# A change to a kernel

A Trainium2 kernel in raw Bass. Each change is traced through the code before it is run; then its result is given, and at the end why.

## The inputs

From the reference program:

~~~python
kernel_name = 'mk_audio_tower_d2_tok_audfeat768_r4_f1310f'
~~~

The reference program's inputs, by name, type and shape:

~~~text
x: float32 [16, 512, 192]
L0_tok_w_qkv: float32 [576, 192]
L0_tok_b_qkv: float32 [576]
L0_tok_w_proj: float32 [192, 192]
L0_tok_b_proj: float32 [192]
L0_attn_qkv_w: float32 [576, 192]
L0_attn_qkv_b: float32 [576]
L0_attn_qkv_B: float32 [576, 192]
L0_attn_proj_w: float32 [192, 192]
L0_attn_proj_b: float32 [192]
L0_attn_proj_B: float32 [192, 192]
L0_ffn_ln1_g: float32 [192]
L0_ffn_ln1_b: float32 [192]
L0_ffn_qkv_w: float32 [192, 576]
L0_ffn_proj_w: float32 [192, 192]
L0_ffn_proj_b: float32 [192]
L0_ffn_ln2_g: float32 [192]
L0_ffn_ln2_b: float32 [192]
L0_ffn_gate_w: float32 [192, 8]
L0_ffn_gate_b: float32 [8]
L0_ffn_w1: float32 [8, 192, 768]
L0_ffn_b1: float32 [8, 768]
L0_ffn_w2: float32 [8, 768, 192]
L0_ffn_b2: float32 [8, 192]
L1_attn_w_qkv: float32 [576, 192]
L1_attn_w_proj: float32 [192, 192]
L1_attn_b_proj: float32 [192]
L1_ffn_w1: float32 [768, 192]
L1_ffn_b1: float32 [768]
L1_ffn_w2: float32 [192, 768]
L1_ffn_b2: float32 [192]
~~~

## The kernel

This version passes the check below. Parts that the changes do not touch are left out, as marked.

~~~python
from contextlib import ExitStack
import numpy as np
import concourse.bass as bass
from concourse import mybir
from concourse.alu_op_type import AluOpType as ALU
ACT = mybir.ActivationFunctionType
F32 = mybir.dt.float32
BF16 = mybir.dt.bfloat16
I32 = mybir.dt.int32
U32 = mybir.dt.uint32
X = mybir.AxisListType.X
P = 128
B = 16
N_IN = 512
C = 192
HEADS = 12
HD = C // HEADS
STRIDE = 4
# ... lines 19 to 21 left out
GROUPS = 3
# ... lines 23 to 26 left out
TG = 512
# ... lines 28 to 30 left out
OT_REG = 0.1
SINKHORN_ITERS = 10
DIAG_VAL = 1000.0
Q_EPS = 1e-8
# ... lines 35 to 58 left out
OFFSET = {}
# ... lines 60 to 64 left out
def build(nc, x, packed, w1, w2, out):
    with ExitStack() as ctx:
# ... lines 67 to 69 left out
        def shared(name):
            part, _, stage = name.partition("_")
# ... lines 72 to 76 left out
        def after(name, n):
            return sem(name), n + B * shared(name)[1]
        def sem(name):
            name = shared(name)[0]
            if name not in sems:
                sems[name] = ctx.enter_context(nc.semaphore(name))
            return sems[name]
        ps = [ctx.enter_context(nc.psum_tensor(f"ps{s}", [P, 4, 512], F32)) for s in range(STREAMS)]
        consts = sb("consts", [P, PACKED])
        def const(name):
            at, rows, cols = OFFSET[name]
# ... lines 88 to 91 left out
        identb = sb("identb", [P, P], BF16)
        diag_off = sb("diag_off", [P, GROUPS, P], BF16)
        diag_one = sb("diag_one", [P, P])
# ... lines 95 to 118 left out
        neg_reg = sb("neg_reg", [P, 1])
# ... lines 120 to 127 left out
        bufs = []
# ... lines 129 to 178 left out
        def dve_stats(dve, part, s, n, keep):
            b = bufs[s]
            nc.vector.bn_stats(b.stats[:, 0:6], b.t1).then_inc(sem(f"{part}_stats"), 1)
            nc.vector.tensor_copy(keep, b.t1).then_inc(sem(f"{part}_kept"), 1)
            dve.wait_ge(*after(f"{part}_stats", n))
            nc.vector.tensor_scalar(allstats[:, bass.ds(n - 1, 1), :].rearrange("p o c -> p (o c)"),
                                    b.stats[:, 0:6], 1.0, None, ALU.mult).then_inc(sem(f"{part}_mv"), 1)
        def rsqrt_steps(y, v, t):
            yield lambda: nc.vector.tensor_scalar(y.bitcast(I32), v.bitcast(I32), -0.5, 1597463007.0,
                                                  ALU.mult, ALU.add)
            for _ in range(3):
                yield lambda: nc.vector.tensor_tensor(t, y, y, ALU.mult)
                yield lambda: nc.vector.scalar_tensor_tensor(out=t, in0=t, scalar=-0.5, in1=v, op0=ALU.mult,
                                                             op1=ALU.mult)
                yield lambda: nc.vector.scalar_tensor_tensor(out=y, in0=t, scalar=1.5, in1=y, op0=ALU.add,
                                                             op1=ALU.mult)
        def dve_normalize(dve, pre, s, n, src, dst):
            nc.vector.tensor_scalar(dst, src, meanvar[:, bass.ds(n - 1, 1), 0:1].rearrange("p o c -> p (o c)"),
                                    rstd[:, bass.ds(n - 1, 1)], ALU.subtract, ALU.mult).then_inc(
                                        sem(f"{pre}_xn"), 1)
        def pe_turn(pe, wait, done, s, n, src, bank):
            pe.wait_ge(*after(wait, n))
            for c in range(2):
                last = nc.tensor.transpose(ps[s][0:HC, bank, c * P:(c + 1) * P],
                                           src[:, c * HC:(c + 1) * HC], ident[:, :])
            last.then_inc(sem(done), 1)
        def act_turned(act, wait, done, s, n, dst, bank, gain=None, bias=None):
            act.wait_ge(*after(wait, n))
            if gain is None:
                nc.scalar.activation(dst, ps[s][0:HC, bank, 0:2 * P].rearrange("p (c n) -> p c n", c=2),
                                     ACT.Copy).then_inc(sem(done), 1)
                return
            for c in range(2):
                last = nc.scalar.activation(dst[:, c, :], ps[s][0:HC, bank, c * P:(c + 1) * P], ACT.Identity,
                                            bias=bias[:, c:c + 1], scale=gain[:, c:c + 1])
            last.then_inc(sem(done), 1)
        def at_pe_qkv(pe, pre, s, n, w):
            pe.wait_ge(*after(f"{pre}_xT", n))
            xT = bufs[s].xT
            for c in range(2):
                nc.tensor.matmul(ps[s][:, 0, 0:2 * C], xT[:, c, 0:P], w[:, c, 0:2 * C],
                                 start=(c == 0), stop=(c == 1))
            for c in range(2):
                last = nc.tensor.matmul(ps[s][:, 1, 0:C], xT[:, c, 0:P], w[:, c, 2 * C:3 * C],
                                        start=(c == 0), stop=(c == 1))
            last.then_inc(sem(f"{pre}_qkv"), 1)
        def dve_split_v(dve, pre, s, n):
            b = bufs[s]
            nc.vector.tensor_copy(b.v_hi, b.v_ext[:, 0:HEADS, :]).then_inc(sem(f"{pre}_vhi"), 1)
            dve.wait_ge(*after(f"{pre}_vhi", n))
            nc.vector.tensor_tensor(b.v_lo, b.v_ext[:, 0:HEADS, :], b.v_hi, ALU.subtract)
        def at_dve_qkv(dve, pre, s, n, bias):
            b = bufs[s]
            dve.wait_ge(*after(f"{pre}_qkv", n))
            qk = ps[s][:, 0, 0:2 * C].rearrange("p (h d) -> p h d", d=HD)
            v = ps[s][:, 1, 0:C].rearrange("p (h d) -> p h d", d=HD)
            if bias is None:
                nc.vector.tensor_copy(b.qk_pad[:, 0:2 * HEADS, 0:HD], qk)
                last = nc.vector.tensor_copy(b.v_ext[:, 0:HEADS, 0:HD], v)
            else:
                bv = bias.rearrange("p (h d) -> p h d", d=HD)
                nc.vector.tensor_tensor(b.qk_pad[:, 0:2 * HEADS, 0:HD], qk, bv[:, 0:2 * HEADS, :], ALU.add)
                last = nc.vector.tensor_tensor(b.v_ext[:, 0:HEADS, 0:HD], v, bv[:, 2 * HEADS:, :], ALU.add)
# ... lines 242 to 244 left out
        def at_pe_turn_qk(pe, pre, s, n):
            pe.wait_ge(*after(f"{pre}_pad", n))
            b = bufs[s]
            for g in range(2 * GROUPS):
# ... lines 249 to 251 left out
        def at_act_qk(act, pre, s, n):
            b = bufs[s]
            act.wait_ge(*after(f"{pre}_qkturned", n))
            flat = ps[s][:, 0:2, :].rearrange("p b n -> p (b n)")
            nc.scalar.activation(b.kT[:, :, 0, :], flat[:, GROUPS * P:2 * GROUPS * P].rearrange(
                "p (g n) -> p g n", g=GROUPS), ACT.Copy)
            nc.scalar.activation(b.qT, flat[:, 0:GROUPS * P].rearrange("p (g n) -> p g n", g=GROUPS),
# ... lines 259 to 264 stand in the diff
        def score_view(s):
            return ps[s][:, :, 0:GROUPS * P].rearrange("p j (g k) -> p j g k", g=GROUPS)
        def at_pe_scores(pe, pre, s, n):
            b = bufs[s]
            pe.wait_ge(*after(f"{pre}_qkT", n))
            for h in HEAD_ORDER:
                g, r = h // 4, 32 * (h % 4)
                last = nc.tensor.matmul(ps[s][:, h % 4, g * P:(g + 1) * P], b.qT[r:r + HD, g, :],
                                        b.kT[r:r + HD, g, 0, :], start=True, stop=True)
            last.then_inc(sem(f"{pre}_scores"), 1)
        def dve_softmax_shift(dve, wait, pre, s, n, sc, a, g, keys):
            b = bufs[s]
            dve.wait_ge(*after(wait, n))
            for k in range(a):
                last = nc.vector.tensor_reduce(b.mx[:, k * g:(k + 1) * g], sc[:, k], X, ALU.max)
# ... lines 280 to 282 left out
            for k in range(a):
                last = nc.vector.tensor_tensor(p4[:, k], sc[:, k],
                                               b.mx[:, k * g:(k + 1) * g].unsqueeze(2).to_broadcast([P, g, keys]),
                                               ALU.subtract)
            last.then_inc(sem(f"{pre}_shifted"), 1)
        def act_exp(act, pre, s, n):
            act.wait_ge(*after(f"{pre}_shifted", n))
            nc.scalar.activation(bufs[s].p, bufs[s].p, ACT.Exp, scale=SCALE).then_inc(sem(f"{pre}_probs"), 1)
# ... lines 291 to 296 left out
        def act_probs(act, pre, s, n):
            act.wait_ge(*after(f"{pre}_pturned", n))
            nc.scalar.activation(bufs[s].pT[:, 0:8 * P],
                                 ps[s][:, 0:2, :].rearrange("p b n -> p (b n)"),
                                 ACT.Copy).then_inc(sem(f"{pre}_pT_a"), 1)
        def dve_probs(dve, pre, s, n):
            dve.wait_ge(*after(f"{pre}_pturned", n))
            nc.vector.tensor_copy(bufs[s].pT[:, 8 * P:12 * P], ps[s][:, 2, :]).then_inc(sem(f"{pre}_pT_b"), 1)
# ... lines 305 to 308 left out
        def at_dve_probs(dve, pre, s, n):
            dve.wait_ge(*after(f"{pre}_pT_hi", n))
            nc.vector.tensor_tensor(bufs[s].pT_lo, ps[s][:, 0:3, :].rearrange("p b n -> p (b n)"),
                                    bufs[s].pT_hi, ALU.subtract).then_inc(sem(f"{pre}_pT_lo"), 1)
# ... lines 313 to 323 left out
        def dve_softmax_norm(dve, pre, s, n, at=0):
# ... lines 325 to 327 left out
            nc.vector.reciprocal(b.rec[:, :], o[:, :, HD]).then_inc(sem(f"{pre}_rec"), 1)
# ... lines 329 to 332 left out
        def pe_project(pe, pre, s, n, w):
            pe.wait_ge(*after(f"{pre}_onT", n))
            for c in range(2):
                last = nc.tensor.matmul(ps[s][:, 1, 0:C], bufs[s].onT[:, c, :], w[:, c, :],
                                        start=(c == 0), stop=(c == 1))
            last.then_inc(sem(f"{pre}_proj"), 1)
# ... lines 339 to 354 left out
        def _(sp):
            sp.dma_start(consts[:, :], packed[:, :]).then_inc(sem("consts_loaded"), 16)
            for s in range(STREAMS):
                sp.dma_start(bufs[s].xT, x[s]).then_inc(sem(f"tok_x{s}"), 16)
# ... lines 359 to 398 left out
        def _(pool):
            nc.gpsimd.memset(ident[:, :], 0.0).then_inc(sem("mask_zero"), 1)
            nc.gpsimd.memset(identb[:, :], 0.0).then_inc(sem("mask_zero"), 1)
            nc.gpsimd.memset(diag_off[:, :, :], 0.0).then_inc(sem("mask_zero"), 1)
            nc.gpsimd.memset(diag_one[:, :], 0.0).then_inc(sem("mask_zero"), 1)
# ... lines 404 to 436 left out
        def _(pe):
# ... lines 438 to 442 left out
            def tok_qk(s, n, dma):
                pe.wait_ge(sem(f"tok_x{s}"), dma)
                xT = bufs[s].xT
                for part in range(2):
                    o = tiles(s, 2 * part, STRIDE)
                    for t in range(STRIDE):
                        for c in range(2):
                            cols = slice(t, N_IN, STRIDE) if part == 0 else slice(t * P, (t + 1) * P)
# ... lines 451 to 453 left out
                    last.then_inc(sem(f"tok_{'qk'[part]}"), 1)
# ... lines 455 to 473 left out
            def tok_scores(s, n, half):
# ... lines 475 to 489 left out
                last.then_inc(sem(f"tok{half}_scores"), 1)
            def tok_pv(s, n, half):
                b = bufs[s]
                pe.wait_ge(*after(f"tok{half}_pT_a", n))
                pe.wait_ge(*after(f"tok{half}_pT_b", n))
                pT = b.pT.rearrange("p (l h n) -> p l h n", l=6, h=2)
# ... lines 496 to 504 left out
                last.then_inc(sem(f"tok{half}_pv" if half == 0 else "tok_pv"), 1)
# ... lines 506 to 517 left out
            for pre, w, pw in (("at", chunks("at_w"), chunks("at_pw")), ("ff", chunks("ff_w"), chunks("ff_pw"))):
                with pe.Fori(0, B - STREAMS + 1, STREAMS) as i:
                    both(lambda s, n: pe_turn(pe, f"{pre}_xn", f"{pre}_xturned", s, n, bufs[s].xn, 0), i + 1)
# ... lines 521 to 525 left out
                    both(lambda s, n: pe_turn(pe, f"{pre}_on", f"{pre}_oturned", s, n, bufs[s].on, 0), i + 1)
                    both(lambda s, n: pe_project(pe, pre, s, n, pw), i + 1)
            with pe.Fori(0, B - STREAMS + 1, STREAMS) as i:
                both(lambda s, n: pe_turn(pe, "ff2_xn", "ff2_xturned", s, n, bufs[s].xn, 0), i + 1)
                def gate(s, n):
                    pe.wait_ge(*after("ff2_xT", n))
                    for c in range(2):
                        last = nc.tensor.matmul(ps[s][:, 1, 0:EXPERTS], bufs[s].xT[:, c, 0:P],
# ... lines 534 to 537 left out
            with pe.Fori(0, B - STREAMS + 1, STREAMS) as i:
# ... lines 539 to 542 left out
                def bias2(s, n):
                    pe.wait_ge(*after("moe_cwT", n))
                    nc.tensor.matmul(ps[s][:, 1, 0:C], bufs[s].onT[0:EXPERTS, 0, :], const("b2"),
# ... lines 546 to 549 left out
            with pe.Fori(0, EXPERTS - 1, 2) as e:
                for k in range(2):
                    pe.wait_ge(sem(f"moe_w1_{k}"), e * 8 + 16)
                    pe.wait_ge(sem(f"moe_w2_{k}"), e * 8 + 16)
                    for g in range(NG):
                        moe_up(pe, e, k, g)
                        if g > 0:
# ... lines 557 to 588 stand in the diff
                if it == 0:
                    pe.wait_ge(*after("l1_kernel_lo", n))
                else:
                    pe.wait_ge(sem("l1_xlo"), halfs(n, it - 1))
                for k in range(HEADS):
                    for part in (b.hi, b.lo):
                        last = nc.tensor.matmul(ps[s][:, 3, SUMS + 2 * k:SUMS + 2 * k + 2],
                                                part[:, k * P:(k + 1) * P], b.x_parts[:, k, :],
                                                start=(part is b.hi), stop=(part is b.lo))
                last.then_inc(sem("l1_sums"), 1)
            def l1_turn_u(s, n):
# ... lines 600 to 608 stand in the diff
            def l1_turn_max(s, n):
                pe.wait_ge(*after("l1_rowmax", n))
                nc.tensor.transpose(ps[s][0:HEADS, 3, 0:P], bufs[s].stats12, ident[:, :]).then_inc(
                    sem("l1_maxturned"), 1)
            def l1_spread_max(s, n):
# ... lines 614 to 660 stand in the diff
            p0 = ps[0]
            pe.wait_ge(sem("q_wmax"), 1)
            for c in range(2):
                last = nc.tensor.transpose(p0[0:HC, 3, c * P:(c + 1) * P], wmax[:, c * HC:(c + 1) * HC], ident[:, :])
            last.then_inc(sem("q_wmaxturned"), 1)
# ... lines 666 to 678 left out
            for c in range(2):
                for m in range(HT):
                    nc.tensor.transpose(tb[0:HC, c, m * P:(m + 1) * P], w1_q[:, m, c * HC:(c + 1) * HC],
                                        identb[:, :])
            for c in range(2):
                for m in range(HT):
                    last = nc.tensor.transpose(tb[:, 2 + m // 3, (m % 3) * C + c * HC:(m % 3) * C + (c + 1) * HC],
                                               w2_q[:, c, m * P:(m + 1) * P], identb[0:HC, 0:HC])
# ... lines 687 to 726 left out
        def _(act):
# ... lines 728 to 739 left out
            for pre in ("at", "ff"):
                with act.Fori(0, B - STREAMS + 1, STREAMS) as i:
                    gain, bias = (const("ln1_g"), const("ln1_b")) if pre == "ff" else (None, None)
                    both(lambda s, n: act_turned(act, f"{pre}_xturned", f"{pre}_xT", s, n,
                                                 bufs[s].xT[:, :, 0:P], 0, gain, bias), i + 1)
# ... lines 745 to 747 left out
                    both(lambda s, n: act_turned(act, f"{pre}_oturned", f"{pre}_onT", s, n, bufs[s].onT, 0), i + 1)
            with act.Fori(0, B - STREAMS + 1, STREAMS) as i:
                both(lambda s, n: act_turned(act, "ff2_xturned", "ff2_xT", s, n, bufs[s].xT[:, :, 0:P], 0,
                                             const("ln2_g"), const("ln2_b")), i + 1)
                def keep(s, n):
                    act.wait_ge(*after("ff2_xT", n))
                    for c in range(2):
                        last = nc.scalar.activation(featT[:, c, bass.ds((i + s) * P, P)],
                                                    bufs[s].xT[:, c, 0:P], ACT.Copy)
# ... lines 757 to 760 left out
            nc.scalar.activation(gw[:, :, 1:2], gw[:, :, 3:4], ACT.Exp).then_inc(sem("moe_gapexp"), 1)
            with act.Fori(0, B - STREAMS + 1, STREAMS) as i:
                def cwT(s, n):
                    act.wait_ge(*after("moe_cwturned", n))
                    nc.scalar.activation(bufs[s].onT[0:EXPERTS, 0, :], ps[s][0:EXPERTS, 0, 0:P],
# ... lines 766 to 768 left out
            with act.Fori(0, EXPERTS - 1, 2) as e:
                for k in range(2):
# ... lines 771 to 773 left out
                    for g in range(NG):
                        act.wait_ge(sem("moe_out"), e * B + k * B + g * 4 + 4)
                        for m in range(HT):
                            act.wait_ge(sem("moe_hidden"), e * (NG * HT) + k * NG * HT + g * HT + m + 1)
                            nc.scalar.activation(he[g % 2][:, m, :], ps[0][:, (g * HT + m) % 4, :], ACT.Gelu,
                                                 bias=b1cur[:, k, m:m + 1]).then_inc(
# ... lines 780 to 795 stand in the diff
                                     ACT.Copy).then_inc(sem("l1_uT"), 1)
            def probs(s, n):
                act.wait_ge(*after("l1_z", n))
                nc.scalar.activation(bufs[s].hi, bufs[s].pT, ACT.Exp).then_inc(sem("l1_probs_hi"), 1)
                act.wait_ge(*after("l1_probs_hi", n))
                nc.scalar.activation(bufs[s].pT, bufs[s].pT, ACT.Exp).then_inc(sem("l1_probs"), 1)
            def l1_stage(post, half, pre):
                if post:
                    uT(*post)
                    probs(*post)
                if pre:
                    act_turned(act, "l1_xturned", "l1_xT", *pre, bufs[pre[0]].xT[:, :, 0:P], 2)
                if post:
# ... lines 809 to 815 stand in the diff
                    act.wait_ge(*after("q_xturned", n))
                    for c in range(2):
                        last = nc.scalar.activation(featT[:, c, bass.ds((i + s) * P, P)],
                                                    ps[s][0:HC, 0, c * P:(c + 1) * P], ACT.Copy)
# ... lines 820 to 822 left out
            for g in range(NG):
                for m in range(HT):
                    k = g * HT + m
                    act.wait_ge(sem("q_up"), k + 1)
                    nc.scalar.activation(gelu_out[:, m, g * TG:(g + 1) * TG], ps[k % 8 // 4][:, k % 4, :],
                                         ACT.Gelu, bias=const("q_b1")[:, m:m + 1],
                                         scale=small[:, 48 + m:49 + m]).then_inc(sem("q_gelu"), 1)
        @block.vector
        def _(dve):
            for s in range(STREAMS):
                nc.vector.memset(bufs[s].qk_pad, 0.0).then_inc(sem("pads_ready"), 1)
                nc.vector.memset(bufs[s].v_ext, 1.0).then_inc(sem("pads_ready"), 1)
            nc.vector.memset(neg_reg[:, :], -1.0 / OT_REG).then_inc(sem("pads_ready"), 1)
# ... lines 836 to 843 left out
            def residual(pre, s, n, h, bias):
                dve.wait_ge(*after(f"{pre}_proj", n))
                nc.vector.tensor_tensor(bufs[s].t1, ps[s][:, 1, 0:C], bias, ALU.add).then_inc(sem(f"{pre}_biased"), 1)
                dve.wait_ge(*after(f"{pre}_biased", n))
                nc.vector.tensor_tensor(bufs[s].t1, h, bufs[s].t1, ALU.add).then_inc(sem(f"{pre}_h"), 1)
            tok_b = const("tok_b")
            def tok_pool(s, n):
                dve.wait_ge(*after("tok_q", n))
                q4 = ps[s][:, 0:2, :].rearrange("p b n -> p (b n)").rearrange("p (t n) -> p n t", t=STRIDE)
                nc.vector.tensor_reduce(bufs[s].xn, q4[:, 0:C, :], X, ALU.max).then_inc(sem("tok_pooled"), 1)
# ... lines 854 to 875 left out
            def tok_qT(s, n):
                dve.wait_ge(*after("tok_turned", n))
                nc.vector.tensor_copy(bufs[s].qT, ps[s][:, 3, 0:GROUPS * P].rearrange(
                    "p (g n) -> p g n", g=GROUPS)).then_inc(sem("tok_qT"), 1)
            with dve.Fori(0, B - STREAMS + 1, STREAMS) as i:
# ... lines 881 to 890 left out
                def tok_out(s, n):
                    dve.wait_ge(*after("tok_proj", n))
                    nc.vector.tensor_tensor(bufs[s].t1, ps[s][:, 1, 0:C], const("tok_pb"), ALU.add).then_inc(sem("tok_h"), 1)
# ... lines 894 to 896 left out
            def rstd_all(part):
                dve.wait_ge(*after(f"{part}_mv", B))
# ... lines 899 to 917 left out
            with dve.Fori(0, B - STREAMS + 1, STREAMS) as i:
                def own_residual(s, n):
                    nc.vector.tensor_scalar(bufs[s].t1, row(n),
                                            meanvar[:, bass.ds(n - 1, 1), 0:1].rearrange("p o c -> p (o c)"),
                                            rstd[:, bass.ds(n - 1, 1)], ALU.subtract, ALU.mult).then_inc(
# ... lines 923 to 927 left out
            with dve.Fori(0, B - STREAMS + 1, STREAMS) as i:
# ... lines 929 to 933 left out
                def ff_out(s, n):
# ... lines 935 to 937 left out
                    nc.vector.tensor_tensor(row(n), row(n), bufs[s].t1, ALU.add).then_inc(sem("ff_sum"), 1)
                both(ff_out, i + 1)
            rstd_all("n3")
            with dve.Fori(0, B - STREAMS + 1, STREAMS) as i:
                both(lambda s, n: dve_normalize(dve, "ff2", s, n, row(n, x3), bufs[s].xn), i + 1)
                def take_logits(s, n):
                    dve.wait_ge(*after("ff_logits", n))
                    nc.vector.tensor_tensor(logits[:, bass.ds(i + s, 1), :].rearrange("p o c -> p (o c)"),
                                            ps[s][:, 1, 0:EXPERTS], const("gate_b"), ALU.add).then_inc(
# ... lines 947 to 967 left out
            link(nc.vector.tensor_tensor(cw[:, :, :], cw[:, :, :], gw[:, :, 2:3].to_broadcast([P, B, EXPERTS]),
                                         ALU.mult))
            link(nc.vector.tensor_tensor(logits[:, :, :], logits[:, :, :],
                                         gw[:, :, 1:2].to_broadcast([P, B, EXPERTS]), ALU.mult))
            nc.vector.tensor_tensor(cw[:, :, :], cw[:, :, :], logits[:, :, :], ALU.add).then_inc(sem("moe_cw"), 1)
            dve.wait_ge(sem("moe_cw"), 1)
            with dve.Fori(0, B - STREAMS + 1, STREAMS) as i:
# ... lines 975 to 979 left out
                def add_bias2(s, n):
                    dve.wait_ge(*after("moe_bias2", n))
                    nc.vector.tensor_tensor(row(n), row(n), ps[s][:, 1, 0:C], ALU.add).then_inc(
# ... lines 983 to 989 left out
            with dve.Fori(0, EXPERTS - 1, 2) as e:
                for k in range(2):
                    nc.vector.tensor_copy(cwcur[:, k, :].unsqueeze(2), cw[:, :, bass.ds(e + k, 1)]).then_inc(
                        sem("moe_cwcur"), 1)
                    dve.wait_ge(sem("moe_cwcur"), e + k + 1)
                    for t in range(B):
                        dve.wait_ge(sem("moe_out"), e * B + k * B + t + 1 + 8)
                        nc.vector.scalar_tensor_tensor(
                            out=hs[:, t, :], in0=ps[1][:, t % 4, 0:C], scalar=cwcur[:, k, t:t + 1],
                            in1=hs[:, t, :], op0=ALU.mult, op1=ALU.add).then_inc(sem("moe_added"), 1)
            dve.wait_ge(sem("moe_added"), EXPERTS * B + 4)
            nc.vector.memset(bufs[0].qk_pad, 0.0)
            nc.vector.memset(bufs[0].v_ext[:, 0:HEADS, :], 1.0)
            for t in range(B):
                nc.vector.bn_stats(allstats[:, t, :], hs[:, t, :]).then_inc(sem("n4_mv"), 1)
            rstd_all("n4")
# ... lines 1006 to 1014 stand in the diff
                                        ALU.add).then_inc(sem("l1_norm2"), 1)
# ... lines 1016 to 1048 stand in the diff
                dve.wait_ge(sem("l1_sums"), half_steps(n, it))
                nc.vector.tensor_reduce(b.n2, ps[s][:, 3, SUMS:SUMS + 2 * HEADS].rearrange(
                    "p (h k) -> p h k", k=2), X, ALU.add).then_inc(sem("l1_summed"), 1)
                dve.wait_ge(sem("l1_summed"), half_steps(n, it))
                if it < 2 * SINKHORN_ITERS - 1:
                    with nc.allow_low_precision(reason="the second part holds what this one leaves"):
                        nc.vector.reciprocal(b.x_parts[:, :, 0], b.n2)
                nc.vector.reciprocal(x, b.n2).then_inc(sem("l1_scaled"), 1)
                dve.wait_ge(sem("l1_scaled"), half_steps(n, it))
                if it < 2 * SINKHORN_ITERS - 1:
                    nc.vector.tensor_tensor(b.x_parts[:, :, 1], x, b.x_parts[:, :, 0],
                                            ALU.subtract).then_inc(sem("l1_xlo"), 1)
            def split_u(s, n):
                b = bufs[s]
                nc.vector.tensor_copy(b.u_parts[:, 0:HEADS], b.rec).then_inc(sem("l1_u0"), 1)
                dve.wait_ge(*after("l1_u0", n))
                nc.vector.tensor_tensor(b.nt, b.rec, b.u_parts[:, 0:HEADS], ALU.subtract).then_inc(
                    sem("l1_ur"), 1)
                dve.wait_ge(*after("l1_ur", n))
                nc.vector.tensor_copy(b.u_parts[:, HEADS:2 * HEADS], b.nt).then_inc(sem("l1_u1"), 1)
# ... lines 1069 to 1084 stand in the diff
                nc.vector.tensor_reduce(b.stats[0:HEADS, 0:1], ps[s][0:HEADS, 3, 0:P], X,
                                        ALU.max).then_inc(sem("l1_headmax"), 1)
                dve.wait_ge(*after("l1_headmax", n))
                nc.vector.reciprocal(b.stats[0:HEADS, 1:2], b.stats[0:HEADS, 0:1]).then_inc(
                    sem("l1_headrec"), 1)
# ... lines 1090 to 1108 stand in the diff
                dve_stats(dve, "n5", s, n, row(n))
            def l1_stage(post, half, pre):
                for it in range(2 * SINKHORN_ITERS):
                    if half:
                        rescale(*half, it)
# ... lines 1114 to 1145 stand in the diff
                both(lambda s, n: dve_normalize(dve, "q", s, n, row(n), bufs[s].xn), i + 1)
                dve.wait_ge(sem("q_featT"), i + STREAMS)
            dve.wait_ge(sem("q_featT"), B)
            A96 = slice(0, HC)
            hi2, lo2, abs2 = small[A96, 0:2], small[A96, 2:4], small[A96, 4:6]
# ... lines 1151 to 1154 left out
            def absmax(dst, src):
                return nc.vector.tensor_reduce(dst, src, X, ALU.max, apply_absolute_value=True)
            nc.vector.tensor_reduce(wmax, w1n.rearrange("p m n -> p n m"), X, ALU.max,
                                    apply_absolute_value=True).then_inc(sem("q_wmax"), 1)
            nc.vector.tensor_reduce(hi2, featT[:, :, :], X, ALU.max)
            link(nc.vector.tensor_reduce(lo2, featT[:, :, :], X, ALU.min))
# ... lines 1161 to 1163 left out
            link(nc.vector.tensor_reduce(wm2, ps[0][A96, 3, 0:2 * P].rearrange("p (c n) -> p c n", c=2), X, ALU.max))
            link(nc.vector.reciprocal(wm2, wm2))
            link(nc.vector.tensor_tensor(wm2, abs2, wm2, ALU.mult))
            for step in rsqrt_steps(abs2, wm2, pw2):
                link(step())
# ... lines 1169 to 1172 left out
            link(nc.vector.tensor_scalar(up2, up2, 1.0, None, ALU.add))
# ... lines 1174 to 1177 left out
            link(nc.vector.reciprocal(rc2, cs2))
# ... lines 1179 to 1183 left out
            def quant_range(pre, rows, at):
# ... lines 1185 to 1191 left out
                sc, lo, hi, rs = (small[:, at + k:at + k + 1] for k in (4, 5, 6, 10))
# ... lines 1193 to 1238 left out
            nc.vector.tensor_reduce(small[:, 30:31], small[:, 64:64 + NG], X, ALU.max).then_inc(sem("q_hmax"), 1)
            dve.wait_ge(sem("q_hmaxturned"), 1)
            nc.vector.tensor_reduce(small[0:1, 31:32], ps[0][0:1, 0, 0:P], X, ALU.max).then_inc(sem("q_hmaxone"), 1)
# ... lines 1242 to 1247 left out
            for g in range(NG):
                part = gelu_out[:, :, g * TG:(g + 1) * TG]
                link(nc.vector.tensor_scalar(part, part, rsh, ROUND, ALU.mult, ALU.add))
                nc.vector.tensor_scalar(hqs[g], part, ROUND, 127.0, ALU.subtract, ALU.min).then_inc(sem("q_hq"), 1)
# ... lines 1252 to 1265 left out
            nc.vector.tensor_tensor(hs[:, :, :], hs[:, :, :], oq, ALU.add).then_inc(sem("result"), 1)
# ... lines 1267 to 1291 left out
    for name, (at, n, cols) in OFFSET.items():
# ... lines 1293 to 1304 left out
~~~

## The check

Each version is built for the chip and then run in the instruction-level simulator with its race detector on. The run must end, and the outputs must be finite and agree with the reference within bounds. A version can fail by a data race, a semaphore race, a deadlock, NaN or inf, wrong values, a read of memory that it has not written, or a refusal by the build. The simulator fills memory that was never written with NaN and refuses most reads of bytes that still belong to an earlier tile. The race detector takes semaphore waits and drains, with what follows from them, as order. Queue order serves between TensorE's matmuls and transposes, except in the row-tile case below; on another engine it does not order a compute instruction's write after an earlier compute instruction's read, whatever the distance. It also counts as data races, when nothing orders them, two engines on one PSUM bank and 32-partition quadrant, reads included; two matmuls from different row tiles of one tiling mode into one bank and quadrant; and two Pool instructions in which different Q7 cores both read or both write the same 16 partitions, the cores being counted from each operand's start partition. A wait on an engine's compute instruction covers its earlier compute instructions. Most reads of SBUF or PSUM bytes last written under another tensor's name are refused, padding included.

## Change 1, to the kernel above

~~~diff
--- before.py
+++ after.py
@@ -259,6 +259,7 @@
                                  ACT.Copy).then_inc(sem(f"{pre}_qkT"), 1)
         HEAD_ORDER = [g * 4 + j for g in range(GROUPS) for j in range(4)]
         SUMS = 400
+        BANK_ORDER = (0, 2, 3, 1)
         TOK_PV = 300
         def place(h):
             return (h % 4) * GROUPS + h // 4
@@ -557,32 +558,30 @@
                             moe_down(pe, e, k, g - 1)
                     moe_down(pe, e, k, NG - 1)
             l1_w, l1_pw = chunks("l1_w"), chunks("l1_pw")
-            def l1_qv(s, n):
-                pe.wait_ge(*after("l1_xT", n))
-                for part in range(2):
-                    for c in range(2):
-                        last = nc.tensor.matmul(ps[s][:, 2, part * C:(part + 1) * C], bufs[s].xT[:, c, 0:P],
-                                                l1_w[:, c, 2 * part * C:(2 * part + 1) * C],
-                                                start=(c == 0), stop=(c == 1))
-                last.then_inc(sem("l1_qv"), 1)
+            def l1_qv(s, n, part, c):
+                if part == 0 and c == 0:
+                    pe.wait_ge(*after("l1_xT", n))
+                last = nc.tensor.matmul(ps[s][:, 2 - part, part * C:(part + 1) * C], bufs[s].xT[:, c, 0:P],
+                                        l1_w[:, c, 2 * part * C:(2 * part + 1) * C],
+                                        start=(c == 0), stop=(c == 1))
+                if c == 1:
+                    last.then_inc(sem("l1_" + "qv"[part]), 1)
             def l1_turn_q(s, n):
                 pe.wait_ge(*after("l1_pad", n))
                 for g in range(GROUPS):
-                    last = nc.tensor.transpose(ps[s][:, 3, g * P:(g + 1) * P],
+                    last = nc.tensor.transpose(ps[s][:, 0, g * P:(g + 1) * P],
                                                bufs[s].qk_pad[:, 4 * g:4 * g + 4, :], ident[:, :])
                 last.then_inc(sem("l1_qturned"), 1)
-            def l1_gram(s, n, j):
-                b = bufs[s]
-                if j == 0:
-                    pe.wait_ge(*after("l1_qT", n))
-                nc.tensor.matmul(ps[s][:, j, 0:GROUPS * P], identb[:, :],
-                                 diag_off[:, :, :].rearrange("p a n -> p (a n)"),
-                                 start=True, stop=False, skip_group_check=True)
-                for g in range(GROUPS):
-                    last = nc.tensor.matmul(ps[s][:, j, g * P:(g + 1) * P], b.qT[32 * j:32 * j + HD, g, :],
-                                            b.qT[32 * j:32 * j + HD, g, :], start=False, stop=True,
-                                            skip_group_check=True)
-                if j == 3:
+            def l1_gram(s, n, j, g):
+                b = bufs[s]
+                if g == 0:
+                    nc.tensor.matmul(ps[s][:, j, 0:GROUPS * P], identb[:, :],
+                                     diag_off[:, :, :].rearrange("p a n -> p (a n)"),
+                                     start=True, stop=False, skip_group_check=True)
+                last = nc.tensor.matmul(ps[s][:, j, g * P:(g + 1) * P], b.qT[32 * j:32 * j + HD, g, :],
+                                        b.qT[32 * j:32 * j + HD, g, :], start=False, stop=True,
+                                        skip_group_check=True)
+                if g == GROUPS - 1:
                     last.then_inc(sem("l1_gram"), 1)
             def l1_half_step(s, n, it):
                 b = bufs[s]
@@ -600,9 +599,10 @@
                 pe.wait_ge(*after("l1_uparts", n))
                 nc.tensor.transpose(ps[s][:, 3, 0:P // 2].bitcast(BF16), bufs[s].u_parts,
                                     identb[:, :]).then_inc(sem("l1_uturned"), 1)
-            def l1_u_rows(s, n):
-                pe.wait_ge(*after("l1_uT", n))
-                for h in range(HEADS):
+            def l1_u_rows(s, n, half):
+                if half == 0:
+                    pe.wait_ge(*after("l1_uT", n))
+                for h in range(8 * half, 8 + 4 * half):
                     last = nc.tensor.matmul(ps[s][:, h // 4, (h % 4) * P:(h % 4 + 1) * P],
                                             pick[:, h, :], bufs[s].uT_parts, start=True, stop=True)
                 last.then_inc(sem("l1_urows"), 1)
@@ -614,47 +614,82 @@
                 pe.wait_ge(*after("l1_maxdiag", n))
                 nc.tensor.matmul(ps[s][:, 3, P:P + HEADS], ones[0:HEADS, :], bufs[s].maxdiag,
                                  start=True, stop=True).then_inc(sem("l1_maxspread"), 1)
-            def l1_pv(s, n):
-                b = bufs[s]
-                pe.wait_ge(*after("l1_probs_lo", n))
+            def l1_pv_diagonal(s, n):
+                nc.tensor.matmul(ps[s][:, 3, 0:HEADS * (HD + 1)], diag_one[:, :], bufs[s].v_ext[:, 0:HEADS, :],
+                                 start=True, stop=False, skip_group_check=True)
+            def l1_pv(s, n, half):
+                b = bufs[s]
                 o = ps[s][:, 3, 0:HEADS * (HD + 1)]
-                nc.tensor.matmul(o, diag_one[:, :], b.v_ext[:, 0:HEADS, :], start=True, stop=False,
-                                 skip_group_check=True)
-                for h in range(HEADS):
+                if half == 0:
+                    pe.wait_ge(*after("l1_probs_lo", n))
+                for h in range(HEADS // 2 * half, HEADS // 2 * (half + 1)):
                     for part in (b.hi, b.lo):
                         for v in (b.v_hi, b.v_lo):
                             last = nc.tensor.matmul(o[:, h * (HD + 1):(h + 1) * (HD + 1)],
                                                     part[:, place(h) * P:(place(h) + 1) * P], v[:, h, :],
                                                     start=False, stop=True, skip_group_check=True)
-                last.then_inc(sem("l1_pv"), 1)
+                if half == 1:
+                    last.then_inc(sem("l1_pv"), 1)
+            def l1_project(s, n, c):
+                if c == 0:
+                    pe.wait_ge(*after("l1_onT", n))
+                last = nc.tensor.matmul(ps[s][:, 1, 0:C], bufs[s].onT[:, c, :], l1_pw[:, c, :],
+                                        start=(c == 0), stop=(c == 1))
+                if c == 1:
+                    last.then_inc(sem("l1_proj"), 1)
             def l1_stage(post, half, pre):
                 for it in range(2 * SINKHORN_ITERS):
                     if half:
                         l1_half_step(*half, it)
+                    if pre and it == 14:
+                        pe.wait_ge(*after("l1_vcopy", pre[1]))
                     if post:
                         if it == 1:
                             l1_turn_u(*post)
-                        if it == 2:
-                            l1_u_rows(*post)
+                        if it in (2, 3):
+                            l1_u_rows(*post, it - 2)
+                        if it == 6:
+                            l1_turn_max(*post)
+                        if it == 7:
+                            l1_spread_max(*post)
+                        if it == 9:
+                            l1_pv_diagonal(*post)
+                        if it in (11, 12):
+                            l1_pv(*post, it - 11)
+                        if it == 13:
+                            pe_turn(pe, "l1_on", "l1_oturned", *post, bufs[post[0]].on, 3)
+                        if it in (14, 15):
+                            l1_project(*post, it - 14)
+                    if pre:
                         if it == 4:
-                            l1_turn_max(*post)
-                        if it == 5:
-                            l1_spread_max(*post)
-                        if it == 8:
-                            l1_pv(*post)
-                        if it == 9:
-                            pe_turn(pe, "l1_on", "l1_oturned", *post, bufs[post[0]].on, 0)
-                        if it == 10:
-                            pe_project(pe, "l1", *post, l1_pw)
-                    if pre:
-                        if it == 5:
                             pe_turn(pe, "l1_xn", "l1_xturned", *pre, bufs[pre[0]].xn, 2)
-                        if it == 6:
-                            l1_qv(*pre)
-                        if it == 12:
+                        if it in (5, 6):
+                            l1_qv(*pre, 0, it - 5)
+                        if it in (8, 10):
+                            l1_qv(*pre, 1, (it - 8) // 2)
+                        if it == 13:
                             l1_turn_q(*pre)
-                        if it in (13, 14, 15, 16):
-                            l1_gram(*pre, it - 13)
+                        if it == 14:
+                            pe.wait_ge(*after("l1_qT", pre[1]))
+                            l1_gram(*pre, 0, 0)
+                            l1_gram(*pre, 0, 1)
+                        if it == 15:
+                            l1_gram(*pre, 0, 2)
+                            l1_gram(*pre, 2, 0)
+                        if it == 16:
+                            l1_gram(*pre, 2, 1)
+                            l1_gram(*pre, 2, 2)
+                        if it == 17:
+                            l1_gram(*pre, 3, 0)
+                            l1_gram(*pre, 3, 1)
+                        if it == 18:
+                            l1_gram(*pre, 3, 2)
+                            if post:
+                                pe.wait_ge(*after("l1_biased", post[1]))
+                            l1_gram(*pre, 1, 0)
+                        if it == 19:
+                            l1_gram(*pre, 1, 1)
+                            l1_gram(*pre, 1, 2)
             sinkhorn_stages(pe, l1_stage)
             with pe.Fori(0, B - STREAMS + 1, STREAMS) as i:
                 both(lambda s, n: pe_turn(pe, "q_xn", "q_xturned", s, n, bufs[s].xn, 0), i + 1)
@@ -780,16 +815,17 @@
                                                      sem("moe_gelu"), 1)
             def qT(s, n):
                 act.wait_ge(*after("l1_qturned", n))
-                nc.scalar.activation(bufs[s].qT, ps[s][:, 3, 0:GROUPS * P].rearrange(
+                nc.scalar.activation(bufs[s].qT, ps[s][:, 0, 0:GROUPS * P].rearrange(
                     "p (g n) -> p g n", g=GROUPS), ACT.Copy).then_inc(sem("l1_qT"), 1)
-            def kernel_exp(s, n):
-                act.wait_ge(*after("l1_gram", n))
-                nc.scalar.activation(bufs[s].hi.rearrange("p (j n) -> p j n", j=4),
-                                     ps[s][:, :, 0:GROUPS * P], ACT.Exp,
-                                     scale=1.0 / OT_REG, bias=neg_reg[:, 0:1])
-                nc.scalar.activation(bufs[s].p.rearrange("p (j n) -> p j n", j=4),
-                                     ps[s][:, :, 0:GROUPS * P], ACT.Exp,
-                                     scale=1.0 / OT_REG, bias=neg_reg[:, 0:1]).then_inc(sem("l1_kernel"), 1)
+            def kernel_exp(s, n, k):
+                b = bufs[s]
+                j = BANK_ORDER[k]
+                act.wait_ge(sem("l1_gram"), n * 4 + (k + 1 - 4))
+                for dst in (b.hi, b.p):
+                    last = nc.scalar.activation(dst[:, j * GROUPS * P:(j + 1) * GROUPS * P],
+                                                ps[s][:, j, 0:GROUPS * P], ACT.Exp,
+                                                scale=1.0 / OT_REG, bias=neg_reg[:, 0:1])
+                last.then_inc(sem("l1_kernel"), 1)
             def uT(s, n):
                 act.wait_ge(*after("l1_uturned", n))
                 nc.scalar.activation(bufs[s].uT_parts, ps[s][0:3 * HEADS, 3, 0:P // 2].bitcast(BF16),
@@ -809,7 +845,8 @@
                     act_turned(act, "l1_oturned", "l1_onT", *post, bufs[post[0]].onT, 0)
                 if pre:
                     qT(*pre)
-                    kernel_exp(*pre)
+                    for k in range(4):
+                        kernel_exp(*pre, k)
             sinkhorn_stages(act, l1_stage)
             with act.Fori(0, B - STREAMS + 1, STREAMS) as i:
                 def keep(s, n):
@@ -1006,9 +1043,9 @@
             def q_squares(s, n):
                 b = bufs[s]
                 q, q2 = b.p[:, 0:C], b.p[:, C:2 * C]
-                dve.wait_ge(*after("l1_qv", n))
-                nc.vector.tensor_copy(q, ps[s][:, 2, 0:C]).then_inc(sem("l1_q"), 1)
                 dve.wait_ge(*after("l1_q", n))
+                nc.vector.tensor_copy(q, ps[s][:, 2, 0:C]).then_inc(sem("l1_qcopy"), 1)
+                dve.wait_ge(*after("l1_qcopy", n))
                 nc.vector.tensor_tensor(q2, q, q, ALU.mult).then_inc(sem("l1_squares"), 1)
                 dve.wait_ge(*after("l1_squares", n))
                 nc.vector.tensor_reduce(b.n2, q2.rearrange("p (h d) -> p h d", d=HD), X,
@@ -1016,33 +1053,39 @@
                 dve.wait_ge(*after("l1_norm2", n))
             def q_newton(s, n, lo, hi):
                 b = bufs[s]
-                for k, step in enumerate(rsqrt_steps(b.sv, b.n2, b.nt)):
+                for k, step in enumerate(rsqrt_steps(b.stats12, b.n2, b.nt)):
                     if lo <= k < hi:
                         step().then_inc(sem("l1_newton"), 1)
                         dve.wait_ge(sem("l1_newton"), n * 10 + (k + 1 - 10))
-            def q_lengths(s, n):
-                b = bufs[s]
-                nc.vector.tensor_tensor(b.sv, b.sv, b.n2, ALU.mult).then_inc(sem("l1_root"), 1)
+            def q_unit(s, n):
+                b = bufs[s]
+                length = b.stats12
+                nc.vector.tensor_tensor(length, length, b.n2, ALU.mult).then_inc(sem("l1_root"), 1)
                 dve.wait_ge(*after("l1_root", n))
-                nc.vector.tensor_scalar(b.sv, b.sv, Q_EPS, None, ALU.add).then_inc(sem("l1_norm"), 1)
+                nc.vector.tensor_scalar(length, length, Q_EPS, None, ALU.add).then_inc(sem("l1_norm"), 1)
                 dve.wait_ge(*after("l1_norm", n))
-                nc.vector.reciprocal(b.sv, b.sv).then_inc(sem("l1_rnorm"), 1)
-            def q_unit(s, n):
-                b = bufs[s]
+                nc.vector.reciprocal(length, length).then_inc(sem("l1_rnorm"), 1)
                 dve.wait_ge(*after("l1_rnorm", n))
                 nc.vector.tensor_tensor(b.qk_pad[:, 0:HEADS, 0:HD], b.p[:, 0:C].rearrange("p (h d) -> p h d", d=HD),
-                                        b.sv.unsqueeze(2).to_broadcast([P, HEADS, HD]), ALU.mult)
+                                        length.unsqueeze(2).to_broadcast([P, HEADS, HD]),
+                                        ALU.mult).then_inc(sem("l1_pad"), 1)
                 nc.vector.memset(b.x_parts[:, :, 0:1], 1.0)
                 nc.vector.memset(b.x_parts[:, :, 1:2], 0.0)
-                nc.vector.tensor_copy(b.v_ext[:, 0:HEADS, 0:HD],
-                                      ps[s][:, 2, C:2 * C].rearrange("p (h d) -> p h d", d=HD)).then_inc(
-                                          sem("l1_pad"), 1)
-                dve.wait_ge(*after("l1_pad", n))
+            def take_v(s, n):
+                dve.wait_ge(*after("l1_v", n))
+                nc.vector.tensor_copy(bufs[s].v_ext[:, 0:HEADS, 0:HD],
+                                      ps[s][:, 1, C:2 * C].rearrange("p (h d) -> p h d", d=HD)).then_inc(
+                                          sem("l1_vcopy"), 1)
+                dve.wait_ge(*after("l1_vcopy", n))
                 dve_split_v(dve, "l1", s, n)
-            def kernel_lo(s, n):
-                b = bufs[s]
-                dve.wait_ge(*after("l1_kernel", n))
-                nc.vector.tensor_tensor(b.lo, b.p, b.hi, ALU.subtract).then_inc(sem("l1_kernel_lo"), 1)
+            def kernel_lo(s, n, k):
+                b = bufs[s]
+                cols = slice(BANK_ORDER[k] * GROUPS * P, (BANK_ORDER[k] + 1) * GROUPS * P)
+                dve.wait_ge(sem("l1_kernel"), n * 4 + (k + 1 - 4))
+                last = nc.vector.tensor_tensor(b.lo[:, cols], b.p[:, cols], b.hi[:, cols], ALU.subtract)
+                if k == 3:
+                    last.then_inc(sem("l1_kernel_lo"), 1)
+            HALF = HEADS // 2 * P
             def rescale(s, n, it):
                 b = bufs[s]
                 x = b.rec if it % 2 == 0 else b.mx
@@ -1069,16 +1112,22 @@
                 dve.wait_ge(*after("l1_u1", n))
                 nc.vector.tensor_tensor(b.u_parts[:, 2 * HEADS:3 * HEADS], b.nt, b.u_parts[:, HEADS:2 * HEADS],
                                         ALU.subtract).then_inc(sem("l1_uparts"), 1)
-            def transport(s, n):
-                b = bufs[s]
-                dve.wait_ge(*after("l1_urows", n))
-                nc.vector.tensor_tensor(b.pT, b.p, ps[s][:, 0:3, :].rearrange("p b n -> p (b n)"),
+            def transport(s, n, half):
+                b = bufs[s]
+                cols = slice(8 * P * half, (8 + 4 * half) * P)
+                dve.wait_ge(*after("l1_urows", 2 * n + (half - 1)))
+                nc.vector.tensor_tensor(b.pT[:, cols], b.p[:, cols],
+                                        ps[s][:, 0:3, :].rearrange("p b n -> p (b n)")[:, cols],
                                         ALU.mult).then_inc(sem("l1_ku"), 1)
-                dve.wait_ge(*after("l1_ku", n))
-                nc.vector.tensor_reduce(b.stats12, b.pT.rearrange("p (h n) -> p h n", h=HEADS), X,
-                                        ALU.max).then_inc(sem("l1_kumax"), 1)
-                dve.wait_ge(*after("l1_kumax", n))
-                nc.vector.tensor_tensor(b.stats12, b.stats12, b.mx, ALU.mult).then_inc(sem("l1_rowmax"), 1)
+            def row_max(s, n, half):
+                b = bufs[s]
+                dve.wait_ge(*after("l1_ku", 2 * n + (half - 1)))
+                nc.vector.tensor_reduce(b.stats12[:, 6 * half:6 * half + 6],
+                                        b.pT[:, half * HALF:(half + 1) * HALF].rearrange("p (h n) -> p h n", n=P),
+                                        X, ALU.max).then_inc(sem("l1_kumax"), 1)
+                if half == 1:
+                    dve.wait_ge(*after("l1_kumax", 2 * n))
+                    nc.vector.tensor_tensor(b.stats12, b.stats12, b.mx, ALU.mult).then_inc(sem("l1_rowmax"), 1)
             def head_max(s, n):
                 b = bufs[s]
                 dve.wait_ge(*after("l1_maxturned", n))
@@ -1090,19 +1139,26 @@
                 dve.wait_ge(*after("l1_headrec", n))
                 nc.vector.tensor_scalar(b.maxdiag, ident[0:HEADS, 0:HEADS], b.stats[0:HEADS, 1:2], SCALE,
                                         ALU.mult, ALU.mult).then_inc(sem("l1_maxdiag"), 1)
-            def scaled_z(s, n):
-                b = bufs[s]
+            def z_rows(s, n):
                 dve.wait_ge(*after("l1_maxspread", n))
-                nc.vector.tensor_tensor(b.sv, b.mx, ps[s][:, 3, P:P + HEADS], ALU.mult).then_inc(
+                nc.vector.tensor_tensor(bufs[s].sv, bufs[s].mx, ps[s][:, 3, P:P + HEADS], ALU.mult).then_inc(
                     sem("l1_sv"), 1)
                 dve.wait_ge(*after("l1_sv", n))
-                pT3 = b.pT.rearrange("p (h n) -> p h n", h=HEADS)
-                nc.vector.tensor_tensor(pT3, pT3, b.sv.unsqueeze(2).to_broadcast([P, HEADS, P]),
-                                        ALU.mult).then_inc(sem("l1_z"), 1)
-            def probs_lo(s, n):
-                b = bufs[s]
-                dve.wait_ge(*after("l1_probs", n))
-                nc.vector.tensor_tensor(b.lo, b.pT, b.hi, ALU.subtract).then_inc(sem("l1_probs_lo"), 1)
+            def scaled_z(s, n, half):
+                b = bufs[s]
+                z = b.pT[:, half * HALF:(half + 1) * HALF].rearrange("p (h n) -> p h n", n=P)
+                last = nc.vector.tensor_tensor(
+                    z, z, b.sv[:, 6 * half:6 * half + 6].unsqueeze(2).to_broadcast([P, 6, P]), ALU.mult)
+                if half == 1:
+                    last.then_inc(sem("l1_z"), 1)
+            def probs_lo(s, n, half):
+                b = bufs[s]
+                cols = slice(half * HALF, (half + 1) * HALF)
+                if half == 0:
+                    dve.wait_ge(*after("l1_probs", n))
+                last = nc.vector.tensor_tensor(b.lo[:, cols], b.pT[:, cols], b.hi[:, cols], ALU.subtract)
+                if half == 1:
+                    last.then_inc(sem("l1_probs_lo"), 1)
             def l1_out(s, n):
                 residual("l1", s, n, row(n), const("l1_pb"))
                 dve.wait_ge(*after("l1_h", n))
@@ -1114,32 +1170,44 @@
                     if post:
                         if it == 0:
                             split_u(*post)
-                        if it == 2:
-                            transport(*post)
-                        if it == 4:
+                        if it in (2, 3):
+                            transport(*post, it - 2)
+                        if it in (4, 5):
+                            row_max(*post, it - 4)
+                        if it == 6:
                             head_max(*post)
-                        if it == 5:
-                            scaled_z(*post)
                         if it == 7:
-                            probs_lo(*post)
-                        if it == 8:
+                            z_rows(*post)
+                        if it in (7, 8):
+                            scaled_z(*post, it - 7)
+                        if it in (10, 11):
+                            probs_lo(*post, it - 10)
+                        if it == 12:
                             dve_softmax_norm(dve, "l1", *post)
-                        if it == 10:
+                        if it == 15:
                             l1_out(*post)
                     if pre:
                         if it == 3:
                             dve_normalize(dve, "l1", *pre, row(pre[1]), bufs[pre[0]].xn)
                         if it == 6:
                             q_squares(*pre)
-                        if it in (7, 8, 9):
-                            q_newton(*pre, 3 * it - 21, 3 * it - 18)
-                        if it == 10:
-                            q_newton(*pre, 9, 10)
-                            q_lengths(*pre)
-                        if it == 11:
+                        if it in (7, 8):
+                            q_newton(*pre, it - 7, it - 6)
+                        if it == 9:
+                            q_newton(*pre, 2, 6)
+                        if it in (10, 11):
+                            q_newton(*pre, 2 * it - 14, 2 * it - 12)
+                        if it == 12:
                             q_unit(*pre)
+                        if it == 13:
+                            take_v(*pre)
+                        if it == 17:
+                            kernel_lo(*pre, 0)
                         if it == 18:
-                            kernel_lo(*pre)
+                            kernel_lo(*pre, 1)
+                        if it == 19:
+                            kernel_lo(*pre, 2)
+                            kernel_lo(*pre, 3)
             sinkhorn_stages(dve, l1_stage)
             rstd_all("n5")
             with dve.Fori(0, B - STREAMS + 1, STREAMS) as i:
~~~

### Trace

1. Hunks in order, without judgement.
- Constants: `BANK_ORDER = (0, 2, 3, 1)`.
- PE `l1_qv`: split by part and c. q goes to bank 2 cols 0:192, v to bank 1 cols 192:384. Semaphores `l1_q`, `l1_v`.
- PE `l1_turn_q`: bank 3 becomes bank 0.
- PE `l1_gram`: split per (j, g), one `l1_gram` increment per bank.
- PE `l1_u_rows`: halves, heads 0..7 (banks 0, 1) and 8..11 (bank 2).
- PE `l1_pv`: diagonal apart, six heads per call, bank 3. `l1_project` is split by c into bank 1 cols 0:192.
- PE `l1_stage`: new schedule. The `on` turn moves from bank 0 to bank 3.
- ACT `qT` reads bank 0. `kernel_exp` runs per bank, `l1_kernel` four per n.
- ACT `l1_stage`: loop over k. The `l1_oturned` line is context.
- DVE: `l1_qcopy`, `stats12` as Newton scratch, `take_v`, `kernel_lo` per bank, `transport`, `row_max`, `scaled_z`, `probs_lo` in halves, new schedule.

2. Who shares a stream? `sinkhorn_stages` is left out. PE uses `ps[s]` for post and pre with `pre[0]`, `post[0]`. With eight banks in `ps` there are two streams, and three pipeline roles one tile apart put post n and pre n+2 on one stream, half on the other. The new `if post: pe.wait_ge(*after("l1_biased", post[1]))` before pre's bank 1 gram agrees with that sharing.

3. Does `l1_u_rows` count right? half 0: range(0, 8); half 1: range(8, 12). Increments per n: 2. `transport` waits `2 * n + (half - 1)`: n=1 gives 1 and 2, n=8 gives 15 and 16, n=16 gives 31 and 32. `l1_ku` and `l1_kumax` have the same form. Columns 0:1024 then 1024:1536 match banks 0, 1 and 2. `row_max` half 0 reads cols 0:768 after transport half 0 (0:1024). Half 1 reads 768:1536 after both, because its wait covers the earlier one. That closes.

4. `l1_gram` order is 0, 2, 3, 1. `kernel_exp` waits `n * 4 + (k + 1 - 4)`: n=1 gives 1..4, n=16 gives 61..64. The bank order matches `BANK_ORDER`. `kernel_lo` uses the same numbers on `l1_kernel`. Each bank's seed matmul has `start=True` on its own bank, and groups 0..2 follow with `start=False`, so their bits stay set.

5. Early bank reuse in pre. At it 4 the `xn` turn writes bank 2. It waits for `l1_xn`, which DVE raises at it 3 after `transport(*post, 1)`; a wait on that instruction covers the earlier bank 2 read. `l1_qv` part 0 waits for `l1_xT`, so ACT has left bank 2. Part 1 at it 8 writes bank 1, whose u rows were read before that same `l1_xn`. These are ordered.

6. `stats12`: pre's Newton writes it from it 7. PE read it in `l1_turn_max` at it 6, and `head_max` at it 6 on DVE waits for `l1_maxturned`. Closed. `v_ext` is overwritten at it 13 after `dve_softmax_norm` at it 12, which belongs to the post tile. Its own wait line is left out, but reading `o` needs `l1_pv`. `project` at it 14 into bank 1 follows `pe.wait_ge(*after("l1_vcopy", pre[1]))`, so v has been read.

7. The attention output turn: which bank does each side name? PE at it 13: `pe_turn(pe, "l1_on", "l1_oturned", *post, bufs[post[0]].on, 3)`, so the transposes write `ps[s][0:96, 3, 0:256]`. ACT: `act_turned(act, "l1_oturned", "l1_onT", *post, bufs[post[0]].onT, 0)`, an unchanged context line, reads `ps[s][0:HC, 0, 0:2 * P]`. The two banks disagree. No other printed PE line puts this turn in bank 0.

8. What is in bank 0 then, and who writes it? Before: u rows 0..3 from it 2. In the same it 13, PE next runs `l1_turn_q(*pre)`, which waits only for `l1_pad` and writes `ps[s][:, 0, g * P:(g + 1) * P]`, g = 0..2, cols 0:384 on all partitions. ACT's read of cols 0:256 starts once `l1_oturned` is met. Does anything order the two?
- ACT before PE: `l1_pad` comes from DVE it 12, `q_unit`. DVE there waits for nothing from ACT's `l1_onT`; DVE first meets that chain at it 15. PE's own `l1_onT` wait is at it 14, after the turn.
- PE before ACT: `l1_oturned` is raised before the q transposes issue, and ACT waits for `l1_qturned` only later, in `qT`.
Neither direction holds. ACT and PE touch the same bank, quadrants and bytes; the Trainium skill's PSUM page says any two engines on one bank and quadrant at once collide, and calls for a semaphore guard by bank. The race exists for every stage that has both post and pre.

9. Values: even without overlap `onT` holds u rows or q transposes, all finite, and the projection is wrong. The race is met first, at the first stage having both roles; in stages without pre only the wrong value remains.

10. Other places: `l1_pv_diagonal` at it 9 writes bank 3 with no wait of its own, and DVE `z_rows` at it 7 reads `ps[s][:, 3, P:P + HEADS]`. With half present, `l1_half_step` at it 9 waits for `l1_xlo` of it 8, which DVE issues after `z_rows`; ordered. If a drain stage has post with half empty, as `if half:` allows, PE goes from `l1_spread_max` straight to the diagonal matmul while DVE reads bank 3. That would be a second race of the same kind; the driver is left out, so it stays secondary.

11. Could a hang come before? PE it 14 waits for `l1_vcopy` from DVE it 13, which needs `l1_v` from PE it 10. PE it 18 waits for `l1_biased`, DVE it 15, needing `l1_proj` from PE it 15. DVE it 17 needs gram bank 0, complete at PE it 15; it 18 needs bank 2 at PE it 16; it 19 needs bank 3 at PE it 18 and bank 1 at PE it 19, whose half step needs `l1_xlo` of it 18. No cycle. Bank 0 gram at it 14 follows `l1_qT`, and operands and dtypes keep legal forms.

12. Weighing: the mismatch of bank 3 written and bank 0 read is certain. Its first consequence is the unordered ACT read against PE's q transposes in bank 0, which the race detector should report before any output is compared. Wrong values rank second. The forecast is a data race.

Verdict before the run: it fails with a data race (chance of passing: 3 in 100).

### Result

The version deadlocked.

~~~text
DeadlockException: Deadlock detected!
simulate(): machine quiescent with 18 timeline(s) still parked — deadlock:
  core 0 I-116: parked on SemWait { wait: SyncWait { sync_type: semaphore, id: 109, ant_name: Some("result"), wait_mode: sem_ge_imm, wait_value: Some(1), wait_reg: None }, receive_overhead_ns: 0 }
  core 0 I-2250: parked on SemWait { wait: SyncWait { sync_type: semaphore, id: 141, ant_name: Some("xT"), wait_mode: sem_ge_reg, wait_value: None, wait_reg: Some("PE_tmp_2217") }, receive_overhead_ns: 29 }
  core 0 I-4739: parked on SemWait { wait: SyncWait { sync_type: semaphore, id: 213, ant_name: Some("l1_z"), wait_mode: sem_ge_reg, wait_value: None, wait_reg: Some("Activation_tmp_4734") }, receive_overhead_ns: 8 }
  core 0 I-6276: parked on SemWait { wait: SyncWait { sync_type: semaphore, id: 165, ant_name: Some("l1_sums"), wait_mode: sem_ge_reg, wait_value: None, wait_reg: Some("DVE_tmp_6273") }, receive_overhead_ns: 7 }
[cut]
~~~

## Trying a fix

PE is parked on `xT`, ACT on `l1_z`, DVE on `l1_sums`. ACT's `l1_stage` runs `probs(*post)`, which waits for `l1_z`, before the `l1_xT` turn. Change 1 moves the second half of `scaled_z`, which raises `l1_z`, from it 5 to DVE it 8, and `l1_qv`, which waits for `l1_xT`, from it 6 to PE it 5. PE stops there after half step 5, so DVE's `rescale` at it 6 gets no `l1_sums`, and `l1_z` never comes. Step 11 left out ACT's order. ACT must turn `xT` before `probs`; delaying PE instead would undo the schedule. Steps 7 and 8's mismatch also needs bank 3 on ACT. Step 10's diagonal needs `l1_sv`, likely for a last stage without half.

~~~diff
--- before.py
+++ after.py
@@ -616,4 +616,5 @@
                                  start=True, stop=True).then_inc(sem("l1_maxspread"), 1)
             def l1_pv_diagonal(s, n):
+                pe.wait_ge(*after("l1_sv", n))
                 nc.tensor.matmul(ps[s][:, 3, 0:HEADS * (HD + 1)], diag_one[:, :], bufs[s].v_ext[:, 0:HEADS, :],
                                  start=True, stop=False, skip_group_check=True)
@@ -839,9 +840,9 @@
                 if post:
                     uT(*post)
-                    probs(*post)
                 if pre:
                     act_turned(act, "l1_xturned", "l1_xT", *pre, bufs[pre[0]].xT[:, :, 0:P], 2)
                 if post:
-                    act_turned(act, "l1_oturned", "l1_onT", *post, bufs[post[0]].onT, 0)
+                    probs(*post)
+                    act_turned(act, "l1_oturned", "l1_onT", *post, bufs[post[0]].onT, 3)
                 if pre:
                     qT(*pre)
~~~

ACT now follows the order of its producers: `l1_uturned` at it 1, `l1_xturned` at it 4, `l1_z` at it 8, `l1_oturned` at it 13. The new `l1_sv` wait at PE it 9 needs only DVE it 7, and its count is one per tile, so it closes no cycle. Bank 3 is free of the turn once `l1_onT` is met at it 14, before its gram. The remaining risk is an alias or a driver order in left-out lines; a pass is expected. Chance of passing: 84 in 100.

The patched version passed the check.

The run confirms that the patched version ends without a deadlock and meets the check; it was not run on a chip. Placing `probs(*post)` after the x turn cures the cycle and keeps the schedule of the change. The bank 3 read and the `l1_sv` wait were not tested alone. That wait rests on a guess at the left-out driver; where half is present, `l1_xlo` already gives its order.

## Why change 1 failed

An engine meets its waits in program order, so a wait holds back every later signal of that engine, related or not. Here ACT's `probs` wait held back the x turn of another tile. The code's waits and each engine's program order decide the case.

In the passing kernel, `scaled_z` ran at iteration 5 and PE's `l1_qv` at 6, after half step 6. `l1_z` therefore needed nothing behind the `l1_xT` wait, and the same ACT order was harmless. A chip would hang too, since the Trainium skill's page "Debugging Trainium Hangs" lists unsatisfiable waits as a cause of hangs.

The trace in hindsight. Step 11 failed. It concluded "No cycle" after following only waits met at iterations 13 to 19, and never placed ACT's `probs` wait on `l1_z`. The order in step 5 holds, but it used the `l1_xT` wait without asking whether ACT could reach the x turn.

Steps 9 and 12 ranked the race of step 8 first, but the stage stops at PE iteration 5, before the turn at iteration 13.

The mismatch of step 7 is a genuine second fault by the code: PE writes bank 3 and ACT read bank 0. The patched version reads bank 3. The race and the wrong values were not seen in a run. Whether a stage without half exposed step 10's diagonal matmul depends on the driver, and this too was not run.

To carry over. When a change moves work between iterations of a pipeline spread over several engines, list every engine's waits in program order, including the engine whose order did not change. For each wait, check that its producer needs nothing issued behind a wait that this engine must still release.
